# Re-batching the routing tail, an earlier fetch of the lead expert's rows into a weight-ring slot, and the resized expert weight rotation

A Trainium2 kernel in Tile, reviewed for correctness before it was run.

## The reference

~~~python
import numpy as np
import jax
import jax.numpy as jnp
def _softmax(x, axis=-1):
    return jax.nn.softmax(x, axis=axis)
def _gelu(x):
    return jax.nn.gelu(x, approximate=True)
def _silu(x):
    return jax.nn.silu(x)
def _sigmoid(x):
    return jax.nn.sigmoid(x)
def _layernorm(x, axis=-1, eps=1e-05):
    m = jnp.mean(x, axis=axis, keepdims=True)
    v = jnp.var(x, axis=axis, keepdims=True)
    return (x - m) / jnp.sqrt(v + eps)
def _scatter_add(tgt, idx, src, axis=0):
    return tgt.at[idx].add(src)
def _segment_sum(src, seg, n):
    return jax.ops.segment_sum(src, seg, n)
kernel_name = 'mk_decoder_postln_d1_seqx_r2_33f22c'
def setup_inputs(seed: int=0):
    np.random.seed(seed)
    _w = jnp.asarray
    def _rec_inputs():
        import jax
        import jax.numpy as jnp
        _rk = jax.random.key(seed)
        x = -0.0002928 + 1 * jax.random.normal(jax.random.fold_in(_rk, 1), (8, 100, 512), jnp.float32)
        _lenS = 100 - jax.random.randint(jax.random.fold_in(_rk, 7), (8,), 0, max(1, 100 // 4) + 1, jnp.int32)
        _lenS2 = 722 - jax.random.randint(jax.random.fold_in(_rk, 8), (8,), 0, max(1, 722 // 4) + 1, jnp.int32)
        _ctx_1024P = jax.random.normal(jax.random.fold_in(_rk, 11), (8, 16, 512), jnp.float32)
        _ctx_1024c = jax.random.dirichlet(jax.random.fold_in(_rk, 511), 0.3 * jnp.ones((16,), jnp.float32), (8, 722))
        _ctx_1024t = jnp.einsum('bsk,bkd->bsd', _ctx_1024c, _ctx_1024P)
        _ctx_1024t = _ctx_1024t * jax.lax.rsqrt(jnp.mean(jnp.square(_ctx_1024t)) + 1e-12) * 0.953939
        ctx_1024 = -1.39393e-06 + 0.999914 * (_ctx_1024t + 0.3 * jax.random.normal(jax.random.fold_in(_rk, 611), (8, 722, 512), jnp.float32))
        return (x, ctx_1024)
    x, ctx_1024 = _rec_inputs()
    def _L0_attn_setup():
        import jax, jax.numpy as jnp
        import numpy as np
        L, B, E, H = (1024, 4, 512, 8)
        D1 = 2 * E
        EPS = 1e-08
        def _toeplitz_mix(v, pos, zero, neg):
            b, h, n, d = v.shape
            m = 2 * n
            a = jnp.concatenate([zero, pos[:, :n - 1], jnp.zeros((h, 1), v.dtype), neg[:, :n - 1][:, ::-1]], axis=-1)
            af = jnp.fft.rfft(a, n=m, axis=-1)
            vf = jnp.fft.rfft(v, n=m, axis=-2)
            y = jnp.fft.irfft(af[None, :, :, None] * vf, n=m, axis=-2)
            return y[:, :, :n, :]
        key = jax.random.key(seed)
        ks = jax.random.split(key, 12)
        std = 0.02
        return {'query': jax.random.normal(ks[0], (L, B, E), jnp.float32), 'key': jax.random.normal(ks[1], (L, B, E), jnp.float32), 'value': jax.random.normal(ks[2], (L, B, E), jnp.float32), 'u_w': jax.random.normal(ks[3], (D1, E), jnp.float32) * std, 'u_b': jax.random.normal(ks[4], (D1,), jnp.float32) * std, 'v_w': jax.random.normal(ks[5], (D1, E), jnp.float32) * std, 'v_b': jax.random.normal(ks[6], (D1,), jnp.float32) * std, 'o_w': jax.random.normal(ks[7], (E, D1), jnp.float32) * std, 'o_b': jax.random.normal(ks[8], (E,), jnp.float32) * std, 'pos': jax.random.normal(ks[9], (H, L - 1), jnp.float32) * std, 'zero': jax.random.normal(ks[10], (H, 1), jnp.float32) * std, 'neg': jax.random.normal(ks[11], (H, L - 1), jnp.float32) * std}
    _L0_attn_all = _L0_attn_setup()
    _L0_attn_in = {k: v for k, v in _L0_attn_all.items() if k in ('key', 'value', 'u_w', 'u_b', 'v_w', 'v_b', 'o_w', 'o_b', 'pos', 'zero', 'neg')}
    del _L0_attn_all
    def _L0_xattn_setup():
        import jax, jax.numpy as jnp
        import numpy as np
        import math
        D_MODEL = 512
        N_HEADS = 16
        key = jax.random.key(seed)
        ks = jax.random.split(key, 11)
        N, L, S = (2, 1024, 1024)
        d = D_MODEL
        s = 1.0 / math.sqrt(d)
        return {'queries': jax.random.normal(ks[0], (N, L, d), dtype=jnp.float32), 'keys': jax.random.normal(ks[1], (N, S, d), dtype=jnp.float32), 'values': jax.random.normal(ks[2], (N, S, d), dtype=jnp.float32), 'Wq': jax.random.normal(ks[3], (d, d), dtype=jnp.float32) * s, 'bq': jax.random.normal(ks[4], (d,), dtype=jnp.float32) * s, 'Wk': jax.random.normal(ks[5], (d, d), dtype=jnp.float32) * s, 'bk': jax.random.normal(ks[6], (d,), dtype=jnp.float32) * s, 'Wv': jax.random.normal(ks[7], (d, d), dtype=jnp.float32) * s, 'bv': jax.random.normal(ks[8], (d,), dtype=jnp.float32) * s, 'Wo': jax.random.normal(ks[9], (d, d), dtype=jnp.float32) * s, 'bo': jax.random.normal(ks[10], (d,), dtype=jnp.float32) * s}
    _L0_xattn_all = _L0_xattn_setup()
    _L0_xattn_in = {k: v for k, v in _L0_xattn_all.items() if k in ('Wq', 'bq', 'Wk', 'bk', 'Wv', 'bv', 'Wo', 'bo')}
    del _L0_xattn_all
    def _L0_ffn_setup():
        import jax, jax.numpy as jnp
        import numpy as np
        B, T, D = (2, 1024, 512)
        E, DFF, TOPK = (8, 2048, 2)
        TEMPERATURE = 1.0
        key = jax.random.key(seed)
        k_x, k_w1, k_w2, k_r = jax.random.split(key, 4)
        x = jax.random.normal(k_x, (B, T, D), dtype=jnp.float32)
        W1 = jax.random.normal(k_w1, (E, DFF, D), dtype=jnp.float32) * 0.02
        W2 = jax.random.normal(k_w2, (E, D, DFF), dtype=jnp.float32) * 0.02
        Wr = jax.random.normal(k_r, (E, D), dtype=jnp.float32) * 0.02
        return {'x': x, 'W1': W1, 'W2': W2, 'Wr': Wr}
    _L0_ffn_all = _L0_ffn_setup()
    _L0_ffn_in = {k: v for k, v in _L0_ffn_all.items() if k in ('W1', 'W2', 'Wr')}
    del _L0_ffn_all
    return {'x': x, 'ctx_1024': ctx_1024, 'L0_attn_key': _L0_attn_in['key'], 'L0_attn_value': _L0_attn_in['value'], 'L0_attn_u_w': _L0_attn_in['u_w'], 'L0_attn_u_b': _L0_attn_in['u_b'], 'L0_attn_v_w': _L0_attn_in['v_w'], 'L0_attn_v_b': _L0_attn_in['v_b'], 'L0_attn_o_w': _L0_attn_in['o_w'], 'L0_attn_o_b': _L0_attn_in['o_b'], 'L0_attn_pos': _L0_attn_in['pos'], 'L0_attn_zero': _L0_attn_in['zero'], 'L0_attn_neg': _L0_attn_in['neg'], 'L0_xattn_Wq': _L0_xattn_in['Wq'], 'L0_xattn_bq': _L0_xattn_in['bq'], 'L0_xattn_Wk': _L0_xattn_in['Wk'], 'L0_xattn_bk': _L0_xattn_in['bk'], 'L0_xattn_Wv': _L0_xattn_in['Wv'], 'L0_xattn_bv': _L0_xattn_in['bv'], 'L0_xattn_Wo': _L0_xattn_in['Wo'], 'L0_xattn_bo': _L0_xattn_in['bo'], 'L0_ffn_W1': _L0_ffn_in['W1'], 'L0_ffn_W2': _L0_ffn_in['W2'], 'L0_ffn_Wr': _L0_ffn_in['Wr']}
def reference(x, ctx_1024, L0_attn_key, L0_attn_value, L0_attn_u_w, L0_attn_u_b, L0_attn_v_w, L0_attn_v_b, L0_attn_o_w, L0_attn_o_b, L0_attn_pos, L0_attn_zero, L0_attn_neg, L0_xattn_Wq, L0_xattn_bq, L0_xattn_Wk, L0_xattn_bk, L0_xattn_Wv, L0_xattn_bv, L0_xattn_Wo, L0_xattn_bo, L0_ffn_W1, L0_ffn_W2, L0_ffn_Wr):
    import jax
    import jax.numpy as jnp
    def _L0_attn_ref(query, key, value, u_w, u_b, v_w, v_b, o_w, o_b, pos, zero, neg):
        import jax, jax.numpy as jnp
        import numpy as np
        L, B, E, H = (1024, 4, 512, 8)
        D1 = 2 * E
        EPS = 1e-08
        def _toeplitz_mix(v, pos, zero, neg):
            b, h, n, d = v.shape
            m = 2 * n
            a = jnp.concatenate([zero, pos[:, :n - 1], jnp.zeros((h, 1), v.dtype), neg[:, :n - 1][:, ::-1]], axis=-1)
            af = jnp.fft.rfft(a, n=m, axis=-1)
            vf = jnp.fft.rfft(v, n=m, axis=-2)
            y = jnp.fft.irfft(af[None, :, :, None] * vf, n=m, axis=-2)
            return y[:, :, :n, :]
        n, b, e = query.shape
        rms = jnp.linalg.norm(query, axis=-1, keepdims=True) * e ** (-0.5)
        x = query / (rms + EPS)
        u = jax.nn.silu(jnp.einsum('nbe,fe->nbf', x, u_w) + u_b)
        v = jax.nn.silu(jnp.einsum('nbe,fe->nbf', x, v_w) + v_b)
        hd = v.shape[-1] // H
        vh = v.reshape(n, b, H, hd).transpose(1, 2, 0, 3)
        y = _toeplitz_mix(vh, pos, zero, neg)
        y = y.transpose(2, 0, 1, 3).reshape(n, b, H * hd)
        out = u * y
        return jnp.einsum('nbf,ef->nbe', out, o_w) + o_b + query
    def _L0_xattn_ref(queries, keys, values, Wq, bq, Wk, bk, Wv, bv, Wo, bo):
        import jax, jax.numpy as jnp
        import numpy as np
        import math
        D_MODEL = 512
        N_HEADS = 16
        N, L, _ = queries.shape
        S = keys.shape[1]
        H = N_HEADS
        q = (queries @ Wq.T + bq).reshape(N, L, H, -1)
        k = (keys @ Wk.T + bk).reshape(N, S, H, -1)
        v = (values @ Wv.T + bv).reshape(N, S, H, -1)
        D = k.shape[-1]
        sm = jnp.einsum('nlhd,nshd->nlhs', q, k) / math.sqrt(D)
        causal_mask = jnp.triu(jnp.ones((L, S), dtype=bool), k=1)
        sm = jnp.where(causal_mask[None, :, None, :], -jnp.inf, sm)
        sm = jax.nn.softmax(sm, axis=-1)
        attn = jnp.einsum('nlhs,nshd->nlhd', sm, v)
        new_values = attn.reshape(N, L, H * D)
        return new_values @ Wo.T + bo
    def _L0_ffn_ref(x, W1, W2, Wr):
        import jax, jax.numpy as jnp
        import numpy as np
        B, T, D = (2, 1024, 512)
        E, DFF, TOPK = (8, 2048, 2)
        TEMPERATURE = 1.0
        logits = jnp.einsum('btd,ed->bte', x, Wr)
        probs = jax.nn.softmax(logits / TEMPERATURE, axis=-1)
        topk_vals, topk_idx = jax.lax.top_k(probs, TOPK)
        router_weights = topk_vals / topk_vals.sum(-1, keepdims=True)
        one_hot = jax.nn.one_hot(topk_idx, E, dtype=x.dtype)
        gate = jnp.einsum('btk,btke->bte', router_weights, one_hot)
        h = jax.nn.silu(jnp.einsum('btd,efd->btef', x, W1))
        y = jnp.einsum('btef,edf->bted', h, W2)
        out = jnp.einsum('bte,bted->btd', gate, y)
        return out
    x = _layernorm(x + _L0_attn_ref(x, L0_attn_key, L0_attn_value, L0_attn_u_w, L0_attn_u_b, L0_attn_v_w, L0_attn_v_b, L0_attn_o_w, L0_attn_o_b, L0_attn_pos, L0_attn_zero, L0_attn_neg), axis=-1)
    x = _layernorm(x + _L0_xattn_ref(x, ctx_1024, ctx_1024, L0_xattn_Wq, L0_xattn_bq, L0_xattn_Wk, L0_xattn_bk, L0_xattn_Wv, L0_xattn_bv, L0_xattn_Wo, L0_xattn_bo), axis=-1)
    x = _layernorm(x + _L0_ffn_ref(x, L0_ffn_W1, L0_ffn_W2, L0_ffn_Wr), axis=-1)
    return x
_drawn_inputs = setup_inputs
def setup_inputs(seed=0):
    import zlib
    import numpy as np
    out = dict(_drawn_inputs(seed))
    spreads = {}
    factors = {'L0_attn_u_w': 8.0,
     'L0_attn_u_b': 8.0,
     'L0_attn_v_w': 8.0,
     'L0_attn_v_b': 8.0,
     'L0_attn_o_w': 8.0,
     'L0_attn_o_b': 14.914,
     'L0_attn_pos': 8.0,
     'L0_attn_zero': 8.0,
     'L0_attn_neg': 8.0,
     'L0_xattn_bq': 3.509,
     'L0_xattn_bk': 64.0}
    for name, (base, spread) in spreads.items():
        noise = np.random.default_rng([zlib.crc32(name.encode()), seed]).standard_normal(out[name].shape)
        drawn = base * np.exp(spread * noise) if base else spread * noise
        out[name] = jnp.asarray(drawn.astype(out[name].dtype))
    for name, factor in factors.items():
        out[name] = (out[name] * factor).astype(out[name].dtype)
    return out
~~~

## The kernel before

This version passed the check below.

Parts that the change does not touch are left out, as marked.

~~~python
import math
from contextlib import ExitStack, contextmanager
import concourse.bass as bass
import concourse.tile as tile
from concourse import mybir
from concourse.masks import make_identity
from concourse._compat import with_exitstack
F32 = mybir.dt.float32
BF16 = mybir.dt.bfloat16
I32 = mybir.dt.int32
AF = mybir.ActivationFunctionType
ALU = mybir.AluOpType
AX = mybir.AxisListType
PE = mybir.EngineType.PE
ACT = mybir.EngineType.Activation
DVE = mybir.EngineType.DVE
POOL = mybir.EngineType.Pool
P = 128
NG = 8
LG = 100
T = NG * LG
HT = T // 2
NT = 7
LT = T - (NT - 1) * P
D = 512
DC = D // P
NH = 8
NHX = 16
DH = D // NHX
NE = 8
NQ = 4
NLAG = 2 * NG - 1
MASKED = -1.0e30
CAP = 256
SLOTS = NE * CAP
ST = CAP // P
NF = 16
PLANS = (
# ... lines 39 to 43 left out
NP = len(PLANS)
EARLY = 96
FAR = 1.0e6
GATE = D
NUM = GATE + NE
RW = 528
# ... lines 50 to 74 left out
):
    nc = tc.nc
    const = ctx.enter_context(tc.tile_pool(name="const", bufs=1))
    ring = ctx.enter_context(tc.tile_pool(name="ring", bufs=8))
    main = ctx.enter_context(tc.tile_pool(name="main", bufs=1))
    dram = ctx.enter_context(tc.tile_pool(name="dram", bufs=1, space=bass.MemoryType.DRAM))
    psum = {}
    @contextmanager
    def banks(name, ones, twos):
        with tc.tile_pool(name=f"ps1{name}", bufs=ones, space=bass.MemoryType.PSUM) as p1, \
                tc.tile_pool(name=f"ps2{name}", bufs=twos, space=bass.MemoryType.PSUM) as p2:
            psum[1], psum[2] = p1, p2
            yield
    def bank1(name):
        return psum[1].tile([P, D], F32, tag="b1", name=name)
    def bank2(name):
        return psum[2].tile([P, 2, D], F32, tag="b2", name=name)
    def weights(src, name):
        w = ring.tile([P, DC, D], F32, tag="w", name=name)
# ... lines 94 to 105 left out
    idx = main.tile([P, 2, NT], I32, tag="idx", name="idx")
    order = main.tile([1, NE], I32, tag="order", name="order")
    plan = main.tile([1, 1], I32, tag="plan", name="plan")
    lead = main.tile([1, 1], I32, tag="lead", name="lead")
    lead_at = []
    place = main.tile([P, NE, NE], F32, tag="place", name="place")
    front = ctx.enter_context(ExitStack())
    kvp = front.enter_context(tc.tile_pool(name="kvp", bufs=1))
    ctx_s = kvp.tile([P, DC, T], F32, tag="ctx_s", name="ctx_s")
    wk_s = ring.tile([P, DC, D], F32, tag="w", name="wk_s")
# ... lines 116 to 119 left out
    xs = main.tile([P, NT, RW], F32, tag="xs", name="xs")
# ... lines 121 to 125 left out
    ident = const.tile([P, P], F32, tag="ident", name="ident")
    make_identity(nc, ident)
    def small(shape, src, name, pool=const):
        t = pool.tile(shape, F32, tag=name, name=name)
# ... lines 130 to 140 left out
    root = const.tile([P, 2, 4], F32, tag="root", name="root")
    nc.vector.memset(root[:, 0, :], 0.5)
    nc.vector.memset(root[:, 1, :], -0.5)
    eps_s = const.tile([P, 1], F32, tag="eps_s", name="eps_s")
    nc.vector.memset(eps_s, 1e-5)
    ones = const.tile([P, P], F32, tag="ones", name="ones")
    nc.vector.memset(ones, 1.0)
    fold = const.tile([P, LT], F32, tag="fold", name="fold")
# ... lines 149 to 151 left out
    ident_b = const.tile([LG, LG], BF16, tag="ident_b", name="ident_b")
    nc.vector.tensor_copy(ident_b, ident[:LG, :LG])
    mask = const.tile([LG, LG], BF16, tag="mask", name="mask")
# ... lines 155 to 160 left out
    low = const.tile([P, NE, NE], F32, tag="low", name="low")
# ... lines 162 to 166 left out
    before = const.tile([P, P], F32, tag="before", name="before")
# ... lines 168 to 172 left out
    first = const.tile([P, NE], F32, tag="first", name="first")
    cum = const.tile([P, NE], F32, tag="cum", name="cum")
# ... lines 175 to 177 left out
    nums = const.tile([P, NE], F32, tag="nums", name="nums")
    room = const.tile([1, NP, NE], F32, tag="room", name="room")
# ... lines 180 to 183 left out
    limit = const.tile([P, NE], F32, tag="limit", name="limit")
    nc.vector.tensor_scalar_add(limit, first, float(CAP))
    count1 = kvp.tile([P, EARLY], I32, tag="count1", name="count1")
    nc.gpsimd.iota(count1, pattern=[[1, EARLY]], base=1, channel_multiplier=0)
    along1 = const.tile([P, EARLY], F32, tag="along1", name="along1")
    nc.gpsimd.tensor_copy(along1, count1)
    number = const.tile([P, NT], I32, tag="number", name="number")
# ... lines 191 to 193 left out
    xg = dram.tile([SLOTS, RW], F32, tag="xg", name="xg")
    z = dram.tile([T, D], F32, tag="z", name="z")
    empty = kvp.tile([P, RW], F32, tag="empty", name="empty")
# ... lines 197 to 204 left out
    def norm(t, name, work, engine):
        n = size(t)
        row = xs[:n, t, :D]
        st = work.tile([P, 6], F32, tag="st", name=f"st_{name}_{t}")
        nc.vector.bn_stats(st[:n], row)
        mv = work.tile([P, 2], F32, tag="mv", name=f"mv_{name}_{t}")
        nc.vector.bn_aggr(mv[:n], st[:n])
        rs = work.tile([P, 1], F32, tag="rs", name=f"rs_{name}_{t}")
        nc.vector.tensor_scalar_add(rs[:n], mv[:n, 1:2], 1e-5)
        nc.gpsimd.tensor_tensor(rs[:n], rs[:n], root[:n, 1, :1], ALU.pow)
        engine.tensor_scalar(row, row, mv[:n, 0:1], rs[:n], ALU.subtract, ALU.mult)
    def project_last(pairs, name):
        p4 = bank1(f"{name}_4")
        for i, (lhs, rhs) in enumerate(pairs):
# ... lines 219 to 230 left out
    with front:
        vx = kvp.tile([LG, NG, D], F32, tag="vx", name="vx")
        kt = kvp.tile([P, DC, T], F32, tag="mid", name="kt")
        with tc.tile_pool(name="work_a", bufs=2) as work, banks("a", 4, 2):
# ... lines 235 to 244 left out
            xt = main.tile([P, DC, T], F32, tag="xt", name="xt")
            ss = const.tile([P, NT], F32, tag="ss", name="ss")
            nc.vector.memset(ss, 1.0)
            xns = [work.tile([P, D], F32, tag="xn", name=f"xn_{t}", bufs=NT) for t in range(NT)]
# ... lines 249 to 265 left out
            with tc.manual_schedule(engines={POOL}):
                with tc.manual_schedule(engines={PE, DVE, ACT}):
# ... lines 268 to 291 left out
                    for t in range(NT):
                        if t == 2:
                            key_out(3, 0, False)
                            key_out(3, 1, True)
                        to_columns(xns[t], xt, t, f"xnt_{t}", nc.scalar.copy if t % 2 else nc.vector.tensor_copy)
                gt = kvp.tile([P, NH, T], F32, tag="big", name="gt")
                uws, vws = [], []
# ... lines 299 to 302 left out
                ows = [weights(ow[i], f"ow_{i}") for i in range(2)]
                nc.sync.dma_start(
                    xg.rearrange("(p s) d -> p s d", p=P),
                    empty.unsqueeze(1).to_broadcast([P, SLOTS // P, RW]),
                )
                def features(w, b, h, name):
# ... lines 309 to 318 left out
                    f = work.tile([P, T], F32, tag=name, name=f"{name}_{h}")
# ... lines 320 to 323 left out
                for h in range(NH):
                    v = features(vws[h // 4], vb_s, h, "v")
                    u = features(uws[h // 4], ub_s, h, "u")
                    y = work.tile([P, T], F32, tag="y", name=f"y_{h}")
# ... lines 328 to 331 left out
                    for k in range(1, NG):
# ... lines 333 to 338 left out
                        )
                    nc.gpsimd.tensor_tensor(gt[:, h, :], u, y, ALU.mult)
                    if h < NT:
                        row = xs[: size(h), h, :D]
                        nc.gpsimd.tensor_scalar_mul(row, row, 2.0)
                        nc.gpsimd.tensor_tensor(row, row, ob_s[: size(h)], ALU.add)
            def values(g):
                pv = bank1(f"pv_{g}")
# ... lines 347 to 357 left out
            x1t = main.tile([P, DC, T], F32, tag="xt", name="x1t")
            def mixed(t):
                n = size(t)
                if t == NT - 1:
                    po = fold_last(last["a"], "po")
                else:
                    po = bank1(f"po_{t}")
                    for h in range(NH):
# ... lines 366 to 371 left out
            def turned(t):
                n = size(t)
                to_columns(xs[:, t, :], x1t, t, f"x1t_{t}", nc.scalar.copy)
                nc.gpsimd.tensor_tensor(xs[:n, t, :D], xs[:n, t, :D], bo_s[:n], ALU.add)
            qa = kvp.tile([P, 2, DC, T], F32, tag="big", name="qa")
            qt, at = qa[:, 0], qa[:, 1]
            def queries(t, o):
                pq = bank1(f"pq_{t}_{o}")
# ... lines 380 to 386 left out
                )
            with tc.manual_schedule(engines={PE}):
                for t in range(NT):
                    if t == NT - 2:
# ... lines 391 to 401 left out
        with tc.tile_pool(name="work_b", bufs=2) as work, banks("b", 2, 3):
            scale = 1.0 / math.sqrt(DH)
            def scores(g):
                scs[g] = [bank2(f"sc_{g}_{i}") for i in range(2)]
                dst = [scs[g][r // 2][:LG, r % 2] for r in range(4)]
                for r in range(4):
                    nc.tensor.matmul(
                        dst[r][:, :HT], ident_b, mask4, start=True, stop=False, skip_group_check=True,
                    )
                for c in range(DC):
                    for r in range(4):
                        rows = slice(DH * r, DH * (r + 1))
                        nc.tensor.matmul(
                            dst[r][:, cols(c)], qt[rows, c, cols(g)], kt[rows, c, cols(g)],
                            start=False, stop=True, skip_group_check=True,
                        )
            def weigh(g, i):
                if i == 0:
                    pr[g] = work.tile([LG, NHX, LG], F32, tag="pr", name=f"pr_{g}", bufs=3)
                sc = scs[g][i]
                top = work.tile([LG, 2, DC], F32, tag="top", name=f"top_{g}_{i}", bufs=3)
# ... lines 423 to 430 left out
                sums = work.tile([LG, 8], F32, tag="sums", name=f"sums_{g}_{i}", bufs=3)
                nc.vector.tensor_reduce(sums, p8, AX.X, ALU.add)
                nc.vector.reciprocal(sums, sums)
                nc.gpsimd.tensor_tensor(
                    p8, p8, sums.unsqueeze(2).to_broadcast([LG, 8, LG]), ALU.mult
                )
            def turn(g, i):
                if i == 0:
                    prt[g] = work.tile([LG, NHX, LG], F32, tag="prt", name=f"prt_{g}", bufs=2)
# ... lines 440 to 448 left out
            def attend(g):
                av = bank1(f"av_{g}")
                for c in range(DC):
                    for r in range(4):
                        rows = slice(DH * r, DH * (r + 1))
                        nc.tensor.matmul(
                            av[rows, cols(c)],
                            vx[:, g, c * P + DH * r : c * P + DH * (r + 1)],
                            prt[g][:, 4 * r + c, :],
                            start=True, stop=True, skip_group_check=True,
                        )
                nc.scalar.copy(at[:, :, cols(g)], av[:, :HT].rearrange("p (c t) -> p c t", c=DC))
            x2t = main.tile([P, DC, T], F32, tag="xt", name="x2t")
            def product(t):
                if t == NT - 1:
                    return fold_last(last["b"], "pw")
                po = bank1(f"pw_{t}")
                for c in range(DC):
                    nc.tensor.matmul(
                        po, at[:, c, toks(t)], wo_s[:, c, :], start=(c == 0), stop=(c == DC - 1)
                    )
                return po
            def spread_last():
                last["b"] = project_last(
                    [(at[:, c, toks(NT - 1)], wo_s[:, c, :]) for c in range(DC)], "pw",
                )
            def statistics(t, po):
# ... lines 476 to 478 left out
                st = work.tile([P, 6], F32, tag="st", name=f"st_b_{t}")
                nc.vector.bn_stats(st[:n], row)
                mv = work.tile([P, 2], F32, tag="mv", name=f"mv_b_{t}", bufs=3)
                nc.vector.bn_aggr(mv[:n], st[:n])
                rs = work.tile([P, 1], F32, tag="rs", name=f"rs_b_{t}", bufs=3)
                nc.vector.tensor_scalar_add(rs[:n], mv[:n, 1:2], 1e-5)
                nc.gpsimd.tensor_tensor(rs[:n], rs[:n], root[:n, 1, :1], ALU.pow)
                moments[t] = mv, rs
            def normed(t):
                n = size(t)
                row = xs[:n, t, :D]
                mv, rs = moments[t]
                nc.vector.tensor_scalar(row, row, mv[:n, 0:1], rs[:n], ALU.subtract, ALU.mult)
            def project(t):
                statistics(t, product(t))
                normed(t)
            sel = work.tile([P, NT, NE], F32, tag="sel", name="sel", bufs=1)
            lgs = {}
            def second_columns(t):
                to_columns(xs[:, t, :], x2t, t, f"x2t_{t}", nc.scalar.copy)
                nc.scalar.dma_start(z[toks(t), :], xs[: size(t), t, :D])
            def logits(t, tiles):
# ... lines 501 to 506 left out
                if t == tiles[0]:
                    lgs[tiles] = work.tile([P, len(tiles), NE], F32, tag="lg", name=f"lg_{t}")
# ... lines 509 to 511 left out
            ahead = work.tile([P, NE], F32, tag="ahead", name="ahead", bufs=1)
            def ranks(load, name):
# ... lines 514 to 516 left out
                eq = work.tile(shape, F32, tag="eq", name=f"eq_{name}", bufs=1)
                nc.vector.tensor_tensor(eq, other, own, ALU.is_equal)
                nc.vector.tensor_tensor(eq, eq, low, ALU.mult)
                more = work.tile(shape, F32, tag="more", name=f"more_{name}", bufs=1)
                nc.vector.tensor_tensor(more, other, own, ALU.is_gt)
                nc.vector.tensor_tensor(more, more, eq, ALU.add)
                rank = work.tile([P, NE], F32, tag="rank", name=f"rank_{name}", bufs=1)
                nc.vector.tensor_reduce(rank, more, AX.X, ALU.add)
                return rank
            def lead_expert(ends):
                load = work.tile([P, NE], F32, tag="load", name="load_a", bufs=1)
# ... lines 528 to 530 left out
                pick = work.tile([P, NE], F32, tag="pick1", name="pick1", bufs=1)
                number1 = work.tile([P, 1], F32, tag="best", name="lead_f", bufs=1)
                nc.vector.tensor_tensor(pick, ahead, nums, ALU.mult)
                nc.vector.tensor_reduce(number1, pick, AX.X, ALU.add)
                nc.vector.tensor_copy(lead, number1[:1])
                tiles = batches[0]
                m, a = len(tiles), tiles[0]
                own = work.tile([P, m, NE], F32, tag="own", name="own", bufs=1)
# ... lines 539 to 542 left out
                where = work.tile([P, m], F32, tag="where", name="where", bufs=1)
                nc.vector.tensor_reduce(where, own, AX.X, ALU.add)
                base = work.tile([P, 1], F32, tag="base", name="base", bufs=1)
# ... lines 546 to 550 left out
            def rank_experts(ends):
                shape = [P, NE, NE]
                load = work.tile([P, NE], F32, tag="load", name="load", bufs=1)
                nc.vector.tensor_tensor(load, ends, first, ALU.subtract)
                key = work.tile([P, NE], F32, tag="key", name="key", bufs=1)
# ... lines 556 to 562 left out
                pick = work.tile(one, F32, tag="pick", name="pick", bufs=1)
# ... lines 564 to 566 left out
                red = work.tile([1, NE], F32, tag="kth", name="kth", bufs=1)
# ... lines 568 to 572 left out
                sorted_loads = work.tile([1, NE], F32, tag="sorted", name="sorted", bufs=1)
                nc.vector.tensor_reduce(sorted_loads, pick, AX.X, ALU.add)
                over = work.tile([1, NP, NE], F32, tag="over", name="over", bufs=1)
# ... lines 576 to 578 left out
                full = work.tile([1, NP], F32, tag="full", name="full", bufs=1)
# ... lines 580 to 582 left out
                best = work.tile([1, 1], F32, tag="best", name="best", bufs=1)
# ... lines 584 to 588 left out
            def begin(tiles):
# ... lines 590 to 592 left out
                red = work.tile([P, m], F32, tag="red", name=f"red_{name}")
                ex = work.tile([P, m, NE], F32, tag="ex", name=f"ex_{name}")
# ... lines 595 to 599 left out
                rk = work.tile([P, m, NE, NE], F32, tag="rk", name=f"rk_{name}", bufs=1)
                tie = work.tile([P, m, NE, NE], F32, tag="tie", name=f"tie_{name}", bufs=1)
# ... lines 602 to 616 left out
            def counts(tiles):
                r = routes[tiles]
                m, s = len(tiles), r["s"]
                pc = bank1(f"pc_{r['name']}")
                whole = m if tiles[-1] < NT - 1 else m - 1
                def count(lhs, rhs, i, j, first_one):
                    nc.tensor.matmul(
                        pc[:, i * NE : j * NE], lhs, rhs, start=first_one, stop=True, skip_group_check=True
                    )
                count(ones, over_tiles(cum, m), 0, m, True)
                count(before, s[:, :whole, :], 0, whole, False)
                if whole < m:
                    count(before[:LT], s[:LT, whole, :], whole, m, False)
                for i in range(m - 1):
                    count(ones, over_tiles(s[:, i, :], m - 1 - i), i + 1, m, False)
                r["pcs"] = pc[:, : m * NE].rearrange("p (g e) -> p g e", g=m)
            def counted(tiles):
# ... lines 634 to 652 left out
            def slots(tiles):
                r = routes[tiles]
                m, a = len(tiles), tiles[0]
                if tiles == batches[0]:
                    pcs = work.tile([P, m, NE], F32, tag="pcs", name="pcs", bufs=1)
# ... lines 658 to 660 left out
                slot = work.tile([P, m, NE], F32, tag="slot", name=f"slot_{r['name']}")
                lohi = work.tile([P, 2, m], F32, tag="lohi", name=f"lohi_{r['name']}")
# ... lines 663 to 668 left out
                nc.vector.tensor_copy(idx[:, :, a : a + m], lohi)
            def scatter(t):
                n = size(t)
                for k in range(2):
                    i = nc.gpsimd.indirect_dma_start(
                        out=xg,
                        out_offset=bass.IndirectOffsetOnAxis(ap=idx[:n, k, t : t + 1], axis=0),
                        in_=xs[:n, t, :],
                        in_offset=None,
                        bounds_check=SLOTS - 1,
                        oob_is_err=False,
                    )
                    for j in put:
                        tc.declare_no_dep(i.ins, j, reason="no slot is used twice")
                    put.append(i.ins)
            scs, pr, prt, put, moments = {}, {}, {}, [], {}
            ready = {j: [] for j in range(-2, NG + 1)}
            for t in range(NT):
                groups = range(t * P // LG, (t * P + size(t) - 1) // LG + 1)
                ready[max(turns.index(g) for g in groups)].append(t)
            batches = (1, 2, 3), (4,), (5, 6), (0,)
            last_tiles = batches[-1]
            routed = {t: b for b in batches for t in b}
            def lead_weights():
                lead_at.append(nc.values_load(
                    lead[:1, :1], engines=(mybir.EngineType.SP,), min_val=0, max_val=NE - 1
                ))
                for q in range(NQ):
                    nc.sync.dma_start(
                        wbuf[q], w1[bass.ds(lead_at[0], 1), q].rearrange("e p c d -> p (e c) d")
                    )
            def lead_columns():
                pt = bank1("xf").rearrange("p (c t) -> p c t", c=DC)
                tiles = batches[0]
                for c in range(DC):
                    for i, t in enumerate(tiles):
                        nc.tensor.matmul(
                            pt[:, c, :EARLY], xs[:, t, c * P : (c + 1) * P], early[:, i, :],
# ... lines 707 to 709 left out
            quads = {}
            def lead_hidden(fs):
                for f in fs:
                    if f % 8 == 0:
                        quads[f // 8] = bank2(f"pf_{f}")
                    dst = quads[f // 8][:, f % 8 // 4, f % 4 * EARLY : (f % 4 + 1) * EARLY]
                    for c in range(DC):
                        nc.tensor.matmul(
                            dst, wbuf[f // DC][:, c, f % DC * P : (f % DC + 1) * P], xf[:, c, :],
                            start=(c == 0), stop=(c == DC - 1),
                        )
            wbuf = [ring.tile([P, DC, D], F32, tag="w", name=f"wbuf_{q}") for q in range(NQ)]
            hf = ring.tile([P, DC, D], F32, tag="w", name="hf").rearrange("p c d -> p (c d)")
            hf = hf.rearrange("p (f n) -> p f n", f=NF)[:, :, :EARLY]
            xf = kvp.tile([P, DC, EARLY], F32, tag="xf", name="xf")
            early = work.tile([P, len(batches[0]), EARLY], F32, tag="early", name="early", bufs=1)
            pools = ExitStack()
            pools.enter_context(banks("b", 2, 3))
            with tc.manual_schedule(engines={PE}):
                queries(1, 0)
                for j in range(2):
# ... lines 731 to 735 left out
                for j in range(NG - 1):
                    g = turns[j]
                    coming = turns[j + 2] if j + 2 < NG else None
                    turn(g, 0)
                    turn(g, 1)
# ... lines 741 to 743 left out
                    for t in ready[j - 2]:
                        second_columns(t)
                    if coming is not None:
                        scores(coming)
                        weigh(coming, 0)
                    for t in ready[j - 2]:
                        logits(t, routed[t])
                        if t == routed[t][-1]:
                            begin(routed[t])
                    if coming is not None:
                        weigh(coming, 1)
# ... lines 755 to 758 left out
            pools.enter_context(banks("c", 4, 2))
            b1, b2, b3, b4 = batches
            with tc.manual_schedule(engines={PE, ACT, DVE, POOL}):
                turn(0, 0)
                turn(0, 1)
                second_columns(4)
                counts(b1)
                counted(b1)
                ends = sums("a")
                gates(b1)
                slots(b1)
                scatter(1)
                scatter(2)
                spread_last()
                attend(0)
                lead_expert(ends)
                lead_weights()
                p5 = product(5)
                p6 = product(6)
                statistics(5, p5)
                scatter(3)
                statistics(6, p6)
                normed(5)
                logits(4, b2)
                begin(b2)
                normed(6)
                p0 = product(0)
                second_columns(5)
                statistics(0, p0)
                lead_columns()
                counts(b2)
                counted(b2)
                gates(b2)
                second_columns(6)
                normed(0)
                slots(b2)
                scatter(4)
                second_columns(0)
                logits(5, b3)
                logits(6, b3)
                begin(b3)
                lead_hidden(range(1))
                logits(0, b4)
                counts(b3)
                begin(b4)
                counted(b3)
                gates(b3)
                slots(b3)
                scatter(5)
                scatter(6)
                lead_hidden(range(1, 3))
                counts(b4)
                counted(b4)
                ends = sums("b")
                gates(b4)
                slots(b4)
                scatter(0)
                rank_experts(ends)
                lead_hidden(range(3, NF))
                for i in range(DC):
                    nc.scalar.activation(
                        hf[:, 4 * i : 4 * i + 4, :],
                        quads[i // 2][:, i % 2, : 4 * EARLY].rearrange("p (f n) -> p f n", f=4),
                        AF.Silu,
                    )
            pools.close()
    both = (mybir.EngineType.SP, POOL)
    _, nth_expert = nc.values_load_multi_w_load_instructions(
        order[:1, :], engines=both, min_val=0, max_val=NE - 1
    )
    taken = nc.values_load(plan[:1, :1], min_val=0, max_val=NP)
    work = ctx.enter_context(tc.tile_pool(name="work_d", bufs=2))
    ring2 = ctx.enter_context(tc.tile_pool(name="ring2", bufs=5))
    wbuf += [
        (ring if i < 7 else ring2).tile([P, DC, D], F32, tag="w", name=f"wbuf_{i}")
        for i in range(NQ, 3 * NQ)
    ]
    rbuf = [work.tile([P, ST, RW], F32, tag="rows", name=f"rows_{i}") for i in range(2)]
    xbuf = [work.tile([P, DC, CAP], F32, tag="xe", name=f"xe_{i}") for i in range(2)]
    gbuf = [work.tile([P, ST], F32, tag="gs", name=f"gs_{i}", bufs=4) for i in range(4)]
    tbuf = [work.tile([P, ST], I32, tag="to", name=f"to_{i}", bufs=4) for i in range(4)]
    g8 = work.tile([P, ST, NE], F32, tag="g8", name="g8", bufs=1)
    count = work.tile([P, T], I32, tag="count", name="count", bufs=1)
    nc.gpsimd.iota(count, pattern=[[1, T]], base=0, channel_multiplier=0)
    along = work.tile([P, T], F32, tag="along", name="along", bufs=1)
    nc.gpsimd.tensor_copy(along, count)
    nth = [NQ]
    def at(k):
        return lead_at[0] if k == 0 else nth_expert[k]
    def expert_weights(src, k):
        ws = []
        for q in range(NQ):
            w = wbuf[nth[0] % len(wbuf)]
            nth[0] += 1
            nc.sync.dma_start(w, src[bass.ds(at(k), 1), q].rearrange("e p c d -> p (e c) d"))
            ws.append(w)
        return ws
    def fetch(k):
        rows = rbuf[k % 2]
        (nc.gpsimd if k else nc.sync).dma_start(
            rows,
            xg.rearrange("(e s p) d -> e s p d", e=NE, p=P)[bass.ds(at(k), 1)]
            .rearrange("e s p d -> p (e s) d"),
        )
    def expert_tokens(k):
        rows, gs, to = rbuf[k % 2], gbuf[k % 4], tbuf[k % 4]
        nc.vector.tensor_tensor(
            g8, rows[:, :, GATE : GATE + NE],
            place[:, k, :].unsqueeze(1).to_broadcast([P, ST, NE]), ALU.mult,
        )
        nc.vector.tensor_reduce(gs, g8, AX.X, ALU.add)
        nc.vector.tensor_copy(to, rows[:, :, NUM])
    def expert_columns(k, ps):
        rows, xe = rbuf[k % 2], xbuf[k % 2]
        for s in range(ST):
            pt = ps.tile([P, DC, P], F32, tag="ph", name=f"xe_{k}_{s}")
            for c in range(DC):
                nc.tensor.transpose(pt[:, c, :], rows[:, s, c * P : (c + 1) * P], ident)
            copy = nc.scalar.copy if k == 0 and s else nc.vector.tensor_copy
            copy(xe[:, :, s * P : (s + 1) * P], pt)
        expert_tokens(k)
    for k in range(2):
        fetch(k)
    firsts, seconds = {0: wbuf[:NQ]}, {0: expert_weights(w2, 0)}
    def sparse(widths):
        nth[0] = 2 * NQ
        inner = ExitStack()
        ps = inner.enter_context(tc.tile_pool(name="ps_d", bufs=4, space=bass.MemoryType.PSUM))
        tmp = inner.enter_context(tc.tile_pool(name="work_f", bufs=2))
        def hidden(k, w):
            n = widths[k]
            a = EARLY if k == 0 else 0
            ht = tmp.tile([P, NF, CAP], F32, tag="ht", name=f"ht_{k}", bufs=1)
            if k == 0:
                nc.vector.tensor_copy(ht[:, :, :a], hf)
            for f2 in range(NF // 2):
                ph = ps.tile([P, 2, CAP], F32, tag="ph", name=f"ph_{k}_{f2}")
# ... lines 896 to 905 left out
        def give(k, s, rows):
            gs, to = gbuf[k % 4], tbuf[k % 4]
            ys = tmp.tile([P, D], F32, tag="ys", name=f"ys_{k}_{s}")
            if k == NE - 1:
                nc.vector.tensor_copy(ys[:, : D // 2], rows[:, : D // 2])
                nc.scalar.copy(ys[:, D // 2 :], rows[:, D // 2 :])
                lasts.append(ys)
                return
            nc.vector.tensor_scalar_mul(ys, rows, gs[:, s : s + 1])
            i = nc.gpsimd.indirect_dma_start(
                out=z,
                out_offset=bass.IndirectOffsetOnAxis(ap=to[:, s : s + 1], axis=0),
                in_=ys,
                in_offset=None,
                bounds_check=T - 1,
                oob_is_err=False,
                compute_op=ALU.add,
            )
# ... lines 924 to 926 left out
        def outputs(k, w, ht):
            n = widths[k]
            if n % P == 0:
                for s in range(n // P):
                    py = ps.tile([P, D], F32, tag="py", name=f"py_{k}_{s}")
# ... lines 932 to 938 left out
            py = [ps.tile([P, D], F32, tag="py", name=f"py_{k}_{o}") for o in range(DC)]
# ... lines 940 to 947 left out
            yt = tmp.tile([P, DC, CAP], F32, tag="yt", name=f"yt_{k}")
            if n < CAP:
                nc.gpsimd.memset(yt[:, :, n:], 0.0)
            for o in range(DC):
                for f in range(NF - DC, NF):
# ... lines 953 to 955 left out
        def turned_outputs(k, yt):
            for s in range((widths[k] + P - 1) // P):
                pr = ps.tile([P, D], F32, tag="ph", name=f"pr_{k}_{s}")
                for c in range(DC):
                    nc.tensor.transpose(
                        pr[:, c * P : (c + 1) * P], yt[:, c, s * P : (s + 1) * P], ident
                    )
                give(k, s, pr)
        yts = {}
        with tc.manual_schedule(engines={PE}):
            expert_columns(0, ps)
            for k in range(NE):
                if k > 0:
                    seconds[k] = expert_weights(w2, k)
                if k + 1 < NE:
                    firsts[k + 1] = expert_weights(w1, k + 1)
                if k + 1 < NE and k > 0:
                    fetch(k + 1)
                ht = hidden(k, firsts[k])
                if k + 1 < NE:
# ... lines 976 to 978 left out
                if k == NE - 1:
                    ns = (widths[k] + P - 1) // P
                    spread = tmp.tile([P, ns, T], F32, tag="spread", name="spread", bufs=1)
                    for i in range(ns):
                        nc.vector.tensor_scalar(
                            spread[:, i, :], along, rbuf[k % 2][:, i, NUM : NUM + 1],
                            gbuf[k % 4][:, i : i + 1], ALU.is_equal, ALU.mult,
                        )
                    zls = []
                    for t in range(NT):
                        zl = tmp.tile([P, D], F32, tag="zl", name=f"zl_{t}", bufs=NT)
                        (nc.scalar if t % 2 else nc.sync).dma_start(zl[: size(t)], z[toks(t), :])
                        zls.append(zl)
                yts[k] = outputs(k, seconds[k], ht)
            if yts[NE - 1] is not None:
                turned_outputs(NE - 1, yts[NE - 1])
            for t in range(NT):
                n = size(t)
                zl = zls[t]
                pz = ps.tile([P, D], F32, tag=("py", "ph")[t % 2], name=f"pz_{t}")
                on_tensor = t in (0, 3, 5)
                if on_tensor:
                    nc.tensor.matmul(pz[:n], ident[:n, :n], zl[:n], start=True, stop=False)
                for i, ys in enumerate(lasts):
                    nc.tensor.matmul(
# ... lines 1004 to 1006 left out
                if on_tensor:
                    row = pz[:n]
                else:
                    row = zl[:n]
                    nc.vector.tensor_tensor(row, pz[:n], row, ALU.add)
                st = tmp.tile([P, 6], F32, tag="st", name=f"st_d_{t}", bufs=3)
                nc.vector.bn_stats(st[:n], row)
                mv = tmp.tile([P, 2], F32, tag="mv", name=f"mv_d_{t}", bufs=3)
                nc.vector.bn_aggr(mv[:n], st[:n])
                rs = tmp.tile([P, 1], F32, tag="rs", name=f"rs_d_{t}", bufs=3)
                nc.vector.tensor_scalar_add(rs[:n], mv[:n, 1:2], 1e-5)
                nc.gpsimd.tensor_tensor(rs[:n], rs[:n], root[:n, 1, :1], ALU.pow)
                mu = tmp.tile([P, 1], F32, tag="mu", name=f"mu_d_{t}", bufs=3)
                nc.gpsimd.tensor_scalar(mu[:n], mv[:n, 0:1], rs[:n], -1.0, ALU.mult, ALU.mult)
                nc.scalar.activation(zl[:n], row, AF.Identity, bias=mu[:n], scale=rs[:n])
                (nc.scalar if t % 2 else nc.sync).dma_start(orows[toks(t), :], zl[:n])
        inner.close()
    def dense():
        inner = ExitStack()
        work = inner.enter_context(tc.tile_pool(name="work_e", bufs=2))
        inner.enter_context(banks("e", 4, 2))
        nth[0] = 0
        def again(src):
            w = wbuf[nth[0] % (2 * NQ)]
            nth[0] += 1
            nc.sync.dma_start(w, src)
            return w
        acc = work.tile([P, DC, T], F32, tag="acc", name="acc", bufs=1)
        nc.gpsimd.tensor_copy(acc, x2t)
        selc = work.tile([NE, NE, P], F32, tag="sel", name="sel", bufs=1)
        nc.vector.tensor_copy(selc, ident[:NE, :NE].unsqueeze(2).to_broadcast([NE, NE, P]))
# ... lines 1038 to 1040 left out
            nc.tensor.transpose(
                pg[:NE, t // 4, t % 4 * P : t % 4 * P + n], xs[:n, t, GATE : GATE + NE], ident[:n, :n]
            )
        gtr = work.tile([NE, T], F32, tag="gtr", name="gtr", bufs=1)
        nc.vector.tensor_copy(gtr[:, :D], pg[:NE, 0, :])
        nc.vector.tensor_copy(gtr[:, D:], pg[:NE, 1, : T - D])
        pairs = wbuf[2 * NQ :]
        def gates(e):
            return pairs[e // 2].rearrange("p c d -> p (c d)")[:, e % 2 * T : (e % 2 + 1) * T]
        for e in range(NE):
            pb = bank2(f"pb_{e}")
            for t in range(2):
                nc.tensor.matmul(pb[:, t, :HT], selc[:, e, :], gtr[:, half(t)], start=True, stop=True)
            copy = nc.scalar.copy if e % 2 else nc.vector.tensor_copy
            copy(gates(e).rearrange("p (t n) -> p t n", t=2), pb[:, :, :HT])
        def hidden(e, q, t, w):
            ht = work.tile([P, DC, HT], F32, tag="ht", name=f"ht_{e}_{q}_{t}", bufs=3)
# ... lines 1058 to 1082 left out
        for e in range(NE):
            for q in range(NQ):
                w1_s = again(w1[e, q])
                w2_s = again(w2[e, q])
# ... lines 1087 to 1092 left out
        for t in range(NT):
# ... lines 1094 to 1097 left out
            st = work.tile([P, 6], F32, tag="st", name=f"st_c_{t}")
            nc.vector.bn_stats(st[:n], pz[:n])
            mv = work.tile([P, 2], F32, tag="mv", name=f"mv_c_{t}")
            nc.vector.bn_aggr(mv[:n], st[:n])
            rs = work.tile([P, 1], F32, tag="rs", name=f"rs_c_{t}")
            nc.scalar.activation(rs[:n], mv[:n, 1:2], AF.Sqrt, bias=eps_s[:n])
            nc.vector.reciprocal(rs[:n], rs[:n])
            zr = work.tile([P, D], F32, tag="zr", name=f"zr_{t}", bufs=3)
            nc.vector.tensor_scalar(zr[:n], pz[:n], mv[:n, 0:1], rs[:n], ALU.subtract, ALU.mult)
            nc.sync.dma_start(orows[toks(t), :], zr[:n])
        inner.close()
    for arm in tc.Switch(taken, n=NP + 1):
        if arm < NP:
            sparse(PLANS[arm])
        else:
            dense()
def _layout(np, inputs):
# ... lines 1115 to 1119 left out
    return [
# ... lines 1121 to 1138 left out
        ("bo", a["L0_xattn_bo"]),
        ("w1", a["L0_ffn_W1"].reshape(NE, NQ, D, DC, P).transpose(0, 1, 4, 3, 2)),
        ("w2", a["L0_ffn_W2"].reshape(NE, D, NQ, DC, P).transpose(0, 2, 4, 3, 1)),
        ("wr", columns(a["L0_ffn_Wr"])),
    ]
def kernel(**inputs):
# ... lines 1145 to 1148 left out
    from concourse.bass_utils import run_bass_kernel_spmd as _run
    nc = _bacc.Bacc("TRN2", target_bir_lowering=False, num_devices=1)
    arrays, args = {}, []
    for name, value in _layout(_np, inputs):
        value = _np.ascontiguousarray(value)
        arrays[f"in_{name}_dram"] = value
        args.append(
            nc.dram_tensor(
# ... lines 1157 to 1159 left out
    args.append(nc.dram_tensor("out_0_dram", (NG, LG, D), F32, kind="ExternalOutput").ap())
    with _tile.TileContext(nc) as tc:
        decoder_kernel(tc, *args)
    r = _run(nc, [arrays], core_ids=[0])
    return r.results[0]["out_0_dram"]
~~~

## The change

The change shortens the hand-over from attention and routing to the sparse expert phase. Tiles are re-batched as (1, 2, 3), (4, 5), (6,), (0,), and the tail is reordered so that logits, counts and early hidden work overlap better. The lead expert's gathered rows are loaded on the SP queue straight after the last scatter, into a spare tile of the weight ring instead of a work buffer opened later. The weight buffer list gives up one tile to pay for this, and the vector engine is held to trace order during the sparse expert loop.

~~~diff
--- before.py
+++ after.py
@@ -623,9 +623,10 @@
                     nc.tensor.matmul(
                         pc[:, i * NE : j * NE], lhs, rhs, start=first_one, stop=True, skip_group_check=True
                     )
                 count(ones, over_tiles(cum, m), 0, m, True)
-                count(before, s[:, :whole, :], 0, whole, False)
+                if whole:
+                    count(before, s[:, :whole, :], 0, whole, False)
                 if whole < m:
                     count(before[:LT], s[:LT, whole, :], whole, m, False)
                 for i in range(m - 1):
                     count(ones, over_tiles(s[:, i, :], m - 1 - i), i + 1, m, False)
@@ -685,9 +686,9 @@
             ready = {j: [] for j in range(-2, NG + 1)}
             for t in range(NT):
                 groups = range(t * P // LG, (t * P + size(t) - 1) // LG + 1)
                 ready[max(turns.index(g) for g in groups)].append(t)
-            batches = (1, 2, 3), (4,), (5, 6), (0,)
+            batches = (1, 2, 3), (4, 5), (6,), (0,)
             last_tiles = batches[-1]
             routed = {t: b for b in batches for t in b}
             def lead_weights():
                 lead_at.append(nc.values_load(
@@ -696,8 +697,14 @@
                 for q in range(NQ):
                     nc.sync.dma_start(
                         wbuf[q], w1[bass.ds(lead_at[0], 1), q].rearrange("e p c d -> p (e c) d")
                     )
+            def leading_rows():
+                nc.sync.dma_start(
+                    rows0,
+                    xg.rearrange("(e s p) d -> e s p d", e=NE, p=P)[bass.ds(lead_at[0], 1)]
+                    .rearrange("e s p d -> p (e s) d"),
+                )
             def lead_columns():
                 pt = bank1("xf").rearrange("p (c t) -> p c t", c=DC)
                 tiles = batches[0]
                 for c in range(DC):
@@ -720,8 +727,11 @@
                         )
             wbuf = [ring.tile([P, DC, D], F32, tag="w", name=f"wbuf_{q}") for q in range(NQ)]
             hf = ring.tile([P, DC, D], F32, tag="w", name="hf").rearrange("p c d -> p (c d)")
             hf = hf.rearrange("p (f n) -> p f n", f=NF)[:, :, :EARLY]
+            spare = ring.tile([P, DC, D], F32, tag="w", name="spare")
+            rows0 = spare.rearrange("p c d -> p (c d)")[:, : ST * RW]
+            rows0 = rows0.rearrange("p (s d) -> p s d", s=ST)
             xf = kvp.tile([P, DC, EARLY], F32, tag="xf", name="xf")
             early = work.tile([P, len(batches[0]), EARLY], F32, tag="early", name="early", bufs=1)
             pools = ExitStack()
             pools.enter_context(banks("b", 2, 3))
@@ -776,44 +786,46 @@
                 p5 = product(5)
                 p6 = product(6)
                 statistics(5, p5)
                 scatter(3)
+                logits(4, b2)
                 statistics(6, p6)
                 normed(5)
-                logits(4, b2)
-                begin(b2)
+                p0 = product(0)
                 normed(6)
-                p0 = product(0)
                 second_columns(5)
                 statistics(0, p0)
+                second_columns(6)
+                logits(5, b2)
+                begin(b2)
                 lead_columns()
+                normed(0)
                 counts(b2)
+                second_columns(0)
                 counted(b2)
                 gates(b2)
-                second_columns(6)
-                normed(0)
+                lead_hidden(range(1))
+                logits(6, b3)
+                logits(0, b4)
                 slots(b2)
                 scatter(4)
-                second_columns(0)
-                logits(5, b3)
-                logits(6, b3)
+                scatter(5)
                 begin(b3)
-                lead_hidden(range(1))
-                logits(0, b4)
+                lead_hidden(range(1, 2))
+                begin(b4)
                 counts(b3)
-                begin(b4)
                 counted(b3)
+                lead_hidden(range(2, 3))
                 gates(b3)
                 slots(b3)
-                scatter(5)
                 scatter(6)
-                lead_hidden(range(1, 3))
                 counts(b4)
                 counted(b4)
                 ends = sums("b")
                 gates(b4)
                 slots(b4)
                 scatter(0)
+                leading_rows()
                 rank_experts(ends)
                 lead_hidden(range(3, NF))
                 for i in range(DC):
                     nc.scalar.activation(
@@ -829,12 +841,12 @@
     taken = nc.values_load(plan[:1, :1], min_val=0, max_val=NP)
     work = ctx.enter_context(tc.tile_pool(name="work_d", bufs=2))
     ring2 = ctx.enter_context(tc.tile_pool(name="ring2", bufs=5))
     wbuf += [
-        (ring if i < 7 else ring2).tile([P, DC, D], F32, tag="w", name=f"wbuf_{i}")
-        for i in range(NQ, 3 * NQ)
+        (ring if i < 6 else ring2).tile([P, DC, D], F32, tag="w", name=f"wbuf_{i}")
+        for i in range(NQ, 3 * NQ - 1)
     ]
-    rbuf = [work.tile([P, ST, RW], F32, tag="rows", name=f"rows_{i}") for i in range(2)]
+    rbuf = [rows0, work.tile([P, ST, RW], F32, tag="rows", name="rows_1", bufs=1)]
     xbuf = [work.tile([P, DC, CAP], F32, tag="xe", name=f"xe_{i}") for i in range(2)]
     gbuf = [work.tile([P, ST], F32, tag="gs", name=f"gs_{i}", bufs=4) for i in range(4)]
     tbuf = [work.tile([P, ST], I32, tag="to", name=f"to_{i}", bufs=4) for i in range(4)]
     g8 = work.tile([P, ST, NE], F32, tag="g8", name="g8", bufs=1)
@@ -854,11 +866,11 @@
             ws.append(w)
         return ws
     def fetch(k):
         rows = rbuf[k % 2]
-        (nc.gpsimd if k else nc.sync).dma_start(
+        nc.gpsimd.dma_start(
             rows,
-            xg.rearrange("(e s p) d -> e s p d", e=NE, p=P)[bass.ds(at(k), 1)]
+            xg.rearrange("(e s p) d -> e s p d", e=NE, p=P)[bass.ds(nth_expert[k], 1)]
             .rearrange("e s p d -> p (e s) d"),
         )
     def expert_tokens(k):
         rows, gs, to = rbuf[k % 2], gbuf[k % 4], tbuf[k % 4]
@@ -876,10 +888,9 @@
                 nc.tensor.transpose(pt[:, c, :], rows[:, s, c * P : (c + 1) * P], ident)
             copy = nc.scalar.copy if k == 0 and s else nc.vector.tensor_copy
             copy(xe[:, :, s * P : (s + 1) * P], pt)
         expert_tokens(k)
-    for k in range(2):
-        fetch(k)
+    fetch(1)
     firsts, seconds = {0: wbuf[:NQ]}, {0: expert_weights(w2, 0)}
     def sparse(widths):
         nth[0] = 2 * NQ
         inner = ExitStack()
@@ -961,9 +972,9 @@
                         pr[:, c * P : (c + 1) * P], yt[:, c, s * P : (s + 1) * P], ident
                     )
                 give(k, s, pr)
         yts = {}
-        with tc.manual_schedule(engines={PE}):
+        with tc.manual_schedule(engines={PE, DVE}):
             expert_columns(0, ps)
             for k in range(NE):
                 if k > 0:
                     seconds[k] = expert_weights(w2, k)
@@ -991,8 +1002,9 @@
                         zls.append(zl)
                 yts[k] = outputs(k, seconds[k], ht)
             if yts[NE - 1] is not None:
                 turned_outputs(NE - 1, yts[NE - 1])
+        with tc.manual_schedule(engines={PE}):
             for t in range(NT):
                 n = size(t)
                 zl = zls[t]
                 pz = ps.tile([P, D], F32, tag=("py", "ph")[t % 2], name=f"pz_{t}")
@@ -1043,9 +1055,9 @@
             )
         gtr = work.tile([NE, T], F32, tag="gtr", name="gtr", bufs=1)
         nc.vector.tensor_copy(gtr[:, :D], pg[:NE, 0, :])
         nc.vector.tensor_copy(gtr[:, D:], pg[:NE, 1, : T - D])
-        pairs = wbuf[2 * NQ :]
+        pairs = wbuf[2 * NQ :] + [spare]
         def gates(e):
             return pairs[e // 2].rearrange("p c d -> p (c d)")[:, e % 2 * T : (e % 2 + 1) * T]
         for e in range(NE):
             pb = bank2(f"pb_{e}")
~~~

## The check

The check is the build for the chip, then a run in the instruction-level simulator with its race detector on. The run must end, and the outputs must be finite and agree with the reference within bounds. The ways it can end:

A. it passes
B. a data race: two accesses to the same memory (SBUF, PSUM or DRAM) that nothing orders, a PSUM bank conflict among them
C. a semaphore race: a wait that different increments can meet, or an increment or clear that is not ordered with a wait and can change what the wait sees
D. deadlock or hang: instructions wait on each other for ever, whether the build finds the cycle, the simulator stops, or the run times out
E. NaN or inf turns up in an output or on the way
F. wrong values: finite, but they differ from the reference by more than the check allows
G. a read of memory that was never written or still holds another tile's data, or an access out of bounds
H. the build refuses the kernel: no space, an operand or instruction that the hardware rules do not allow, or a check of the builder such as low-precision accumulation
I. the chip stops the program with an error

## The review, before the run

**Least trusted: the `wbuf` rotation in `sparse`.** The list now has 4 tiles plus `range(NQ, 3 * NQ - 1)`, which is 7 more, so 11. Before, it had 12. `expert_weights` still picks `wbuf[nth[0] % len(wbuf)]`, and `sparse` still starts at `nth[0] = 2 * NQ`.

- At k = 0, `firsts[0]` is wbuf 0..3 and `seconds[0]` is wbuf 4..7.
- `firsts[1] = expert_weights(w1, 1)` takes counters 8, 9, 10, 11, which are tiles 8, 9, 10 and **0**.
- That call is traced before `ht = hidden(k, firsts[k])`, whose `w[0]` is wbuf[0].
- Tile keeps the traced order of conflicting accesses, so the DMA waits for the `lead_hidden` reads of wbuf[0], and `hidden(0)` then waits for the DMA. Expert 0's columns from 96 on use quarter 3 of the next expert's W1 in place of their own quarter 0.
- At k = 1, `seconds[1]` takes 1, 2, 3, 4 and `firsts[2]` takes 5, 6, 7, 8. Tile 8 is `firsts[1][0]`, not yet read by `hidden(1)`.
- In general `firsts[k+1][3]` has counter 8k+11 and `firsts[k][0]` has counter 8k. They differ by 11, so they share a tile for k = 0..6. Only expert 7 escapes.
- Three sets of four are live when `hidden(k)` is traced, so 12 tiles are needed. Every reuse is ordered by a dependency, so this is neither a race nor a deadlock, only wrong data.

**Size of the error.** 512 of 2048 hidden units are wrong for seven of the eight experts.
- With W1 and W2 at 0.02 and inputs near unit scale, h has a variance of about 0.05.
- The wrong quarter shifts an expert's output by roughly sqrt(512 · 2 · 0.05 · 0.0004), about 0.14.
- After gating this is about 0.1 on a layer-normed output of spread 1. An fp32 comparison should not accept that.
- Only the dense arm would hide it. With a mean load of 200 against `CAP = 256`, the seeded input should take a sparse plan.

**Checked and found safe**
- Ring slots: 4 early `wbuf`, `hf`, `spare`, and `wbuf` 4 and 5 make 8 of 8. `ring2` holds 6..10, which is 5 of 5. `wo_s` is last read by `product(0)`, before `spare` is first written.
- `rows0` shape: `ST * RW` = 1056 of 2048 elements, viewed as [P, 2, 528]. This matches its DMA source and the later indexing.
- `leading_rows` is traced after `scatter(0)`, so the read of `xg` depends on every scatter. `lead_at[0]` was loaded for SP, the issuing engine.
- `fetch(2)` overwrites `rows0` after `expert_columns(0)` has read it. The write-after-read is tracked.
- `counts((6,))`: m = 1 and whole = 0. The guard skips the empty matmul, and the `before[:LT]` count covers the 32 rows.
- One-bank PSUM: from `counts(b2)` to `slots(b2)`, the count bank plus short-lived column and logits banks fit in four. `lead_hidden` uses both two-bank tiles and nothing later in the tail appears to need one.
- Work tiles: `lg`, `red` and `ex` have two buffers. `begin(b3)` and `begin(b4)` come after `gates(b2)`, so at most two batches are live.
- `manual_schedule(engines={PE, DVE})`: both engines follow one trace order whose producers precede consumers, so no cycle of data dependencies appears.
- Dense arm: `again` uses wbuf 0..7, and `pairs` is wbuf 8..10 plus `spare`, the four tiles that eight gate rows need.

**Residual doubt.** The omitted parts of `begin` and `counted` must handle a batch made only of the 32-row tile. The old batch (5, 6) already contained that tile.

Chances: A 3%, B 1%, C 1%, D 3%, E 1%, F 86%, G 2%, H 3%, I 0%.

Forecast: F

## The result

The version gave wrong values.

~~~text
output 0 (8, 100, 512): relative error 9.922e-02 (under 2e-2 is asked for); farthest at (1, 69, 74): 1.0900381803512573 for 1.5932817459106445
~~~

## The repair

A later version passed the same check. Against the failing version:

~~~diff
--- before.py
+++ after.py
@@ -972,23 +972,23 @@
                         pr[:, c * P : (c + 1) * P], yt[:, c, s * P : (s + 1) * P], ident
                     )
                 give(k, s, pr)
         yts = {}
         with tc.manual_schedule(engines={PE, DVE}):
             expert_columns(0, ps)
             for k in range(NE):
                 if k > 0:
                     seconds[k] = expert_weights(w2, k)
-                if k + 1 < NE:
-                    firsts[k + 1] = expert_weights(w1, k + 1)
                 if k + 1 < NE and k > 0:
                     fetch(k + 1)
                 ht = hidden(k, firsts[k])
+                if k + 1 < NE:
+                    firsts[k + 1] = expert_weights(w1, k + 1)
                 if k + 1 < NE:
                     expert_columns(k + 1, ps)
                 if k > 0 and yts[k - 1] is not None:
                     turned_outputs(k - 1, yts[k - 1])
                 if k == NE - 1:
                     ns = (widths[k] + P - 1) // P
                     spread = tmp.tile([P, ns, T], F32, tag="spread", name="spread", bufs=1)
                     for i in range(ns):
                         nc.vector.tensor_scalar(
~~~

## Which parts matter

Each of these was run through the same check:

- only the part of the repair at lines 986 to 986 (from `if k + 1 < NE:`) of the failing version: gave wrong values, as before

## Why

**The fault.** The weight list lost one tile, but the loop still asked for the next expert's W1 before reading the current one. The lines that meet are `for i in range(NQ, 3 * NQ - 1)`, the index `w = wbuf[nth[0] % len(wbuf)]`, and this order in `sparse`:

`firsts[k + 1] = expert_weights(w1, k + 1)`
`ht = hidden(k, firsts[k])`

`wbuf` now holds 4 + 7 = 11 tiles, where it held 12. When `hidden(k)` is traced, three sets of four have been handed out: `firsts[k]`, `seconds[k]` and `firsts[k + 1]`. That is 12 tiles from a list of 11.

**The arithmetic.**
- `firsts[0]` is `wbuf[:NQ]`, tiles 0 to 3. `seconds[0]` takes counters 4 to 7. `sparse` then sets `nth[0] = 2 * NQ`, which is 8.
- Trip k = 0: `firsts[1]` takes counters 8, 9, 10, 11, which are tiles 8, 9, 10 and 0. Tile 0 is `firsts[0][0]`.
- Trip k = 1: `seconds[1]` takes 12 to 15 (tiles 1 to 4) and `firsts[2]` takes 16 to 19 (tiles 5, 6, 7, 8). Tile 8 is `firsts[1][0]`.
- In general `firsts[k]` starts at counter 8k and `firsts[k + 1]` ends at 8k + 11. They differ by 11, so they share a tile for k = 0 to 6.

The DMA is traced before the read, so `hidden(k)` waits for it and reads the fourth quarter of the next expert's W1 where its own first quarter should be. The tile is fully written and every access is ordered, so there is no race, NaN or unwritten read. The result is finite and wrong. `hf` is spared, because `lead_hidden` reads `wbuf` before `sparse` begins.

If `hidden` indexes quarters as `lead_hidden` does (`wbuf[f // DC]`), 512 of 2048 hidden units are wrong in seven experts. The review put the effect at about 0.1. The tool reports `relative error 9.922e-02 (under 2e-2 is asked for)`.

**The repair.** It moves the W1 call below `ht = hidden(k, firsts[k])`. At k = 0 tile 0 is then overwritten only after `hidden(0)` has read it. At k = 1, tiles 1 to 4 held the rest of `firsts[0]` and `seconds[0][0]`, whose readers are in trip 0. Tiles 5 to 8 held the rest of `seconds[0]` and `firsts[1][0]`, also read by then. At each load at most eight tiles are needed, the set being loaded included, and 11 are enough. This cures the fault; the counters are unchanged and only the trace order moves.

**The part run.** Adding the later call at line 986 while keeping the early one still gave wrong values. The early call still writes tile 0 before `hidden(0)`. The extra call then takes counters 12 to 15, tiles 1 to 4, and tile 4 is `seconds[0][0]`, still to be read by `outputs(0)`. With 11 tiles and this repair, the early call therefore has to go. Removing it alone would leave `firsts[1]` undefined (not run).

Going back to 12 tiles with the old order would also separate the sets, as in the version before the change. That needs another slot (not run here).

**Not settled.** The bodies of `hidden` and `outputs` are partly left out, so the exact hidden units and the error size are an estimate. The message does not name the arm taken. The repair touches only `sparse`, though, and it turned the result, so a sparse plan ran. The re-batching, the `leading_rows` load, `rows0` and the DVE order all stay in the passing version and are not at fault.

## On a chip

Most likely yes: the chip would also give wrong values, and nothing in this fault raises an error, because the overwriting DMA is ordered before the matmuls that read the tile. This rests on the code's trace order and tile arithmetic; no chip run is shown.

## The review in hindsight

The review was right in both cause and letter. The deciding step was to write out the counters against the new list length: "`firsts[1] = expert_weights(w1, 1)` takes counters 8, 9, 10, 11, which are tiles 8, 9, 10 and **0**". It then noticed that this call is traced before `hidden(0)` reads tile 0. It also saw that tracked dependencies turn such reuse into wrong data and not a race, which separated F from B.

"12 tiles are needed" is right for the call order as written; the repair kept 11 and moved one call. One point was thinner than it read. The error size assumed that `hidden`, partly left out, splits its quarters as `lead_hidden` does. The tool's 9.922e-02 agrees with the estimate but does not prove that split.

The expectation of a sparse plan rested on a mean load of 200 against `CAP = 256`. The repair, confined to `sparse`, confirms it. The residual doubt about a batch holding only the 32-row tile is closed for this input by the repaired version passing with that batching.

## What to carry to other kernels

When a change shortens a list that is indexed modulo its length, write out the counters for two or three trips, then for a general trip, and count the sets still to be read at each write. A call that prefetches before the current set is used needs room for both sets and for everything else still live. Dependency tracking orders such reuse but does not preserve the lost contents, so the run can end cleanly with finite wrong numbers, as here. A repair that moves a call must remove the old call too: here, adding the later one alone still gave wrong values.
